# A change to a kernel

A Trainium2 kernel in raw Bass. Each change is traced through the code before it is run; then its result is given, and at the end why.

## The inputs

From the reference program:

~~~python
kernel_name = 'mk_xattn_ffn_d1_seqx_r8_6b2e9e'
~~~

The reference program's inputs, by name, type and shape:

~~~text
x: float32 [32, 128, 128]
ctx_1024: float32 [32, 128, 128]
L0_xattn_Wq: float32 [128, 128]
L0_xattn_bq: float32 [128]
L0_xattn_Wk: float32 [128, 128]
L0_xattn_bk: float32 [128]
L0_xattn_Wv: float32 [128, 128]
L0_xattn_bv: float32 [128]
L0_xattn_Wo: float32 [128, 128]
L0_xattn_bo: float32 [128]
L0_ffn_wqkv: float32 [2, 128, 1536]
L0_ffn_q_scale: float32 [2, 64]
L0_ffn_k_scale: float32 [2, 64]
L0_ffn_wo: float32 [2, 512, 128]
L0_ffn_ln_g: float32 [2, 128]
L0_ffn_ln_b: float32 [2, 128]
L0_ffn_w1: float32 [2, 128, 682]
L0_ffn_b1: float32 [2, 682]
L0_ffn_w2: float32 [2, 341, 128]
L0_ffn_b2: float32 [2, 128]
~~~

## The kernel

This version passes the check below. Parts that the changes do not touch are left out, as marked.

~~~python
from contextlib import ExitStack
import concourse.bass as bass
from concourse import mybir
fp32 = mybir.dt.float32
bf16 = mybir.dt.bfloat16
ALU = mybir.AluOpType
ACT = mybir.ActivationFunctionType
AX = mybir.AxisListType
LEAD = 4
class Signal:
    def __init__(self, sem, per):
        self.sem, self.per = sem, per
def after(signal, g, k=None):
    return (g + LEAD) * signal.per + (signal.per if k is None else k)
def pipeline(eng, step, count, lags):
    head = lags + lags % 2
    for t in range(head):
        step(t, t % 2, lambda lag, t=t: lag <= t)
    with eng.Fori(head // 2, count // 2) as pair:
        step(2 * pair, 0, lambda lag: True)
        step(2 * pair + 1, 1, lambda lag: True)
    for t in range(count, count + lags):
        step(t, t % 2, lambda lag, t=t: t - lag < count)
def build(nc, ins, out):
    x, ctx_in = ins["x"], ins["ctx_1024"]
    NS, T, D = x.shape
    HX, DX = 16, 8
    HL, DL = 8, 64
    LAYERS = ins["L0_ffn_wqkv"].shape[0]
    INNER = HL * DL
    HID = ins["L0_ffn_w2"].shape[1]
    NJ = (HID + 127) // 128
    REST = HID - 128 * (NJ - 1)
    CH = 4
    EPS = 1e-5
    SCALE_X = float(DX) ** -0.5
    SCALE_L = 8.0
    NG, GW, SLOTS = HX // 2, 2 * DX, 6
# ... lines 39 to 45 stand in the diff
            return ctx.enter_context(nc.sbuf_tensor(name, shape, dt))
        def signal(name, per=1):
            return Signal(ctx.enter_context(nc.semaphore(name)), per)
        x_all = sb("x_all", [128, NS, D])
        y_all = sb("y_all", [128, NS, D])
        ident = sb("ident", [128, 128])
        identb = sb("identb", [128, 128], bf16)
        shiftm = sb("shiftm", [128, 128])
        bandm = sb("bandm", [128, CH * 128], bf16)
        ropex = sb("ropex", [128, 2, DX])
        ropel = sb("ropel", [128, 4, DL])
        scales = sb("scales", [128, 4, DL])
        tab = sb("tab", [128, 4, DL])
        gmask = sb("gmask", [128, 2])
        selin = sb("selin", [3 * HX, HX])
        sel = sb("sel", [3 * HX, HX, 128], bf16)
        nhalf = sb("nhalf", [128, 2 * HL])
        wx_in = sb("wx_in", [128, 4, D])
        wx = sb("wx", [128, 4, D])
        biasx = sb("biasx", [128, 3 * D])
        box = sb("box", [128, D])
        wqkv = sb("wqkv", [128, 3 * INNER])
        wol = sb("wol", [128, INNER // 128, D])
        w1 = sb("w1", [128, 2 * HID])
        w2 = sb("w2", [128, NJ, D])
        b1 = sb("b1", [128, 2, NJ])
# ... lines 72 to 109 left out
        oT = sb("oT", [128, INNER])
# ... lines 111 to 113 left out
        ps = ctx.enter_context(nc.psum_tensor("ps", [128, 8, 512], fp32))
        S = lambda n: ctx.enter_context(nc.semaphore(n))
# ... lines 116 to 132 left out
        l_yb, l_ht, l_htc = signal("l_yb"), signal("l_ht"), signal("l_htc", 2)
        l_qk, l_vp = signal("l_qk"), signal("l_vp")
        l_raw, l_sq, l_v, l_ss, l_ssc, l_rn = (signal(n) for n in ("l_raw", "l_sq", "l_v", "l_ss", "l_ssc", "l_rn"))
        l_t2, l_t1, l_add, l_rot = signal("l_t2", 2), signal("l_t1"), signal("l_add"), signal("l_rot")
        l_qkt, l_qktc = signal("l_qkt"), signal("l_qktc")
        l_s, l_max, l_sub, l_exp, l_pt, l_ptc, l_pv, l_rsum, l_o = (
            signal(n, HL // CH) for n in ("l_s", "l_max", "l_sub", "l_exp", "l_pt", "l_ptc", "l_pv", "l_rsum", "l_o"))
        l_ot, l_otc, l_wo = signal("l_ot"), signal("l_otc"), signal("l_wo")
        y_attn = signal("y_attn")
# ... lines 142 to 161 left out
        def _(eng):
# ... lines 163 to 170 left out
            def load(t, p):
                eng.dma_start(x_all[:, bass.ds(t, 1), :], x[bass.ds(t, 1), :, :].rearrange("s t d -> t s d"))\
                   .then_inc(x_in[p], 16)
                eng.dma_start(ctxb[:, p:p + 1, :], ctx_in[bass.ds(t, 1), :, :].rearrange("s t d -> t s d"))\
# ... lines 175 to 177 left out
            with eng.Fori(1, NS // 2) as pair:
# ... lines 179 to 187 left out
            with eng.Fori(0, LAYERS) as layer:
                def of(name):
                    return ins["L0_ffn_" + name][bass.ds(layer, 1)]
                eng.wait_ge(l_qk.sem, after(l_qk, layer * NS - 1))
                settle(eng)
                eng.wait_ge(l_vp.sem, after(l_vp, layer * NS - 1))
                settle(eng)
                eng.wait_ge(l_wo.sem, after(l_wo, layer * NS - 1))
                settle(eng)
                eng.wait_ge(l_t1.sem, after(l_t1, layer * NS - 1))
                settle(eng)
                eng.dma_start(wqkv[:, :], of("wqkv").rearrange("a d n -> d (a n)")).then_inc(wl_in, 16)
                eng.dma_start(wol[:, :, :], of("wo").rearrange("a (c p) n -> p (a c) n", p=128)).then_inc(wl_in, 16)
# ... lines 201 to 206 left out
                eng.wait_ge(f_w1.sem, after(f_w1, layer * NS - 1))
                settle(eng)
                eng.wait_ge(f_w2.sem, after(f_w2, layer * NS - 1))
                settle(eng)
                eng.wait_ge(f_hid.sem, after(f_hid, layer * NS - 1))
                settle(eng)
                eng.wait_ge(f_tc.sem, after(f_tc, layer * NS - 1))
# ... lines 214 to 229 left out
            n = NS // OUT_CHUNKS
# ... lines 231 to 236 left out
        def _(eng):
# ... lines 238 to 241 left out
            for i in range(4):
                mm = eng.transpose(ps[:, 0, i * 128:(i + 1) * 128], wx_in[:, i, :], ident[:, :])
            mm.then_inc(setup_t, 1)
            eng.wait_ge(setup_e, 1)
            eng.wait_ge(setup_v, N_SETUP)
            def step_x(t, p, active):
# ... lines 248 to 260 left out
                def project_out():
                    g = t - X_OUT
                    bank1_read()
                    eng.wait_ge(x_o.sem, after(x_o, g))
                    eng.matmul(ps[:, 1, 384:512], oT[:, 0:128], wx[:, 3, :], start=True, stop=True)\
                       .then_inc(x_wo.sem, 1)
# ... lines 267 to 273 left out
                def project_qk():
                    g, b = t - X_PROJ, (p - X_PROJ) % 2
                    eng.wait_ge(x_trc.sem, after(x_trc, g))
                    eng.matmul(ps[:, 1, 0:128], hT[:, b, 0, :], wx[:, 0, :], start=True, stop=True)
                    eng.matmul(ps[:, 1, 128:256], hT[:, b, 1, :], wx[:, 1, :], start=True, stop=True)\
                       .then_inc(x_proj.sem, 1)
                def parts_T(i):
# ... lines 281 to 283 left out
                    for n in range(4):
                        mm = eng.matmul(ps[0:KG, 2 + i % 2, n * 128:(n + 1) * 128],
                                        parts[:, b, i // 2, (i % 2) * 4 + n, :, :].rearrange("p s d -> p (s d)"),
                                        identb[:, :], start=True, stop=True)
                    mm.then_inc(x_qkt.sem, 1)
                def scores(c):
# ... lines 290 to 292 left out
                    for n in range(2):
                        mm = eng.matmul(ps[:, 4 + c % 2, n * 256:(n + 1) * 256], qx[:, b, 2 * c + n, :],
                                        kx[:, b, 2 * c + n, :, :].rearrange("p a b -> p (a b)"), start=True, stop=True)
                    mm.then_inc(x_s.sem, 1)
# ... lines 297 to 345 left out
                if active(X_PARTS):
                    parts_T(0)
                    parts_T(1)
                if active(X_WEIGH):
                    scores_T(4)
                if active(X_PARTS):
                    project_v()
                if active(X_OUT):
                    project_out()
                if active(X_PROJ):
                    project_in()
                if active(X_PARTS):
                    parts_T(2)
                    parts_T(3)
                if active(X_WEIGH):
                    scores_T(5)
                if active(X_SCORE):
                    maxima_T()
                if active(X_PROJ):
                    project_qk()
            pipeline(eng, step_x, NS, X_Y)
            with eng.Fori(0, LAYERS) as layer:
                base = layer * NS
                def step_l(t, p, active):
                    def tokens_T():
# ... lines 371 to 376 stand in the diff
                        eng.wait_ge(l_htc.sem, after(l_htc, g))
                        eng.wait_ge(l_sq.sem, after(l_sq, g - 1))
                        for c in range(2):
                            mm = eng.matmul(ps[:, 1 + c, :], hT[:, b, 0, :], wqkv[:, c * INNER:(c + 1) * INNER],
                                            start=True, stop=True)
                        mm.then_inc(l_qk.sem, 1)
                    def project_v():
# ... lines 384 to 389 stand in the diff
                        g, b = base + t - L_SCORE, (p - L_SCORE) % 2
                        eng.wait_ge(l_rot.sem, after(l_rot, g))
                        eng.wait_ge(l_sub.sem, after(l_sub, g - 1))
                        for i in range(2 * INNER // 128):
                            mm = eng.transpose(ps[:, 4 + i // 4, (i % 4) * 128:(i % 4 + 1) * 128],
                                               rot[:, b, i * 128:(i + 1) * 128], ident[:, :])
                        mm.then_inc(l_qkt.sem, 1)
                    def scores():
                        g, b = base + t - L_SCORE, (p - L_SCORE) % 2
                        eng.wait_ge(l_qktc.sem, after(l_qktc, g))
                        for c in range(2):
                            eng.matmul(ps[:, 4 + c, :], identb[:, :], bandm[:, :], start=True, stop=True)
                        for h in range(HL):
                            r, c, s = DL * (h % 2), h % 2, h // 2
                            q = qkT[r:r + DL, b, s * 128:(s + 1) * 128]
                            k = qkT[r:r + DL, b, INNER + s * 128:INNER + (s + 1) * 128]
                            mm = eng.matmul(ps[:, 4 + c, s * 128:(s + 1) * 128], q, k,
                                            start=False, stop=True, skip_group_check=True)
                            if s == CH - 1:
                                mm.then_inc(l_s.sem, 1)
# ... lines 410 to 419 stand in the diff
                        mm.then_inc(l_pt.sem, 1)
                    def weigh(c):
                        g, b = base + t - L_WEIGH, (p - L_WEIGH) % 2
                        eng.wait_ge(l_ptc.sem, after(l_ptc, g, c + 1))
                        if c == 0:
                            eng.wait_ge(l_v.sem, after(l_v, g))
                        for s in range(CH):
                            mm = eng.matmul(ps[:, 6 + c, s * (DL + 1):(s + 1) * (DL + 1)],
# ... lines 428 to 470 stand in the diff
                        eng.wait_ge(f_yb.sem, after(f_yb, g))
                        eng.wait_ge(f_norm.sem, after(f_norm, g - 2))
                        eng.matmul(ps[:, 5 * b, 0:D // 2], shiftm[:, :], yb[:, b, D // 2:D], start=True, stop=True)\
                           .then_inc(f_sh.sem, 1)
                    def tokens_T():
                        g, b = base + t - F_NORM, (p - F_NORM) % 2
                        eng.wait_ge(f_norm.sem, after(f_norm, g))
                        eng.wait_ge(f_tc.sem, after(f_tc, g - 1))
                        eng.transpose(ps[:, 1, 0:128], xn[:, b, :], ident[:, :]).then_inc(f_t.sem, 1)
                    def expand():
                        g, b = base + t - F_UP, (p - F_UP) % 2
                        eng.wait_ge(f_tc.sem, after(f_tc, g))
                        eng.wait_ge(f_hid.sem, after(f_hid, g - 2))
                        for half, bank in ((1, 3 + 4 * b), (0, 2 + 4 * b)):
                            for j in range(NJ):
                                lo = half * HID + 128 * j
                                mm = eng.matmul(ps[0:rows(j), bank, j * 128:(j + 1) * 128],
                                                w1[:, lo:lo + rows(j)], hT[:, b, 0, :], start=True, stop=True)
                            mm.then_inc(f_w1.sem, 1)
                    def contract():
                        g, b = base + t - F_DOWN, (p - F_DOWN) % 2
                        eng.wait_ge(f_hid.sem, after(f_hid, g))
                        eng.wait_ge(y_in.sem, after(y_in, g + NS - 1))
                        for j in range(NJ):
                            k = rows(j) + (j == NJ - 1)
                            mm = eng.matmul(ps[:, 4, 0:128], hid[0:k, b, j, :], w2[0:k, j, :],
                                            start=(j == 0), stop=(j == NJ - 1))
                        mm.then_inc(f_w2.sem, 1)
                    if active(F_STAT):
                        shift()
                    if active(F_UP):
                        expand()
                    if active(F_DOWN):
                        contract()
# ... lines 505 to 510 stand in the diff
            begin(eng, x_trc, x_hi, x_qkc, x_toptc, x_exp, x_pvc, l_htc, l_raw, l_sq, l_v, l_qktc, l_exp, l_ptc, l_otc,
                  f_tc, f_gate)
            eng.wait_ge(setup_t, 1)
            eng.activation(wx[:, :, :].rearrange("p a b -> p (a b)"), ps[:, 0, :], ACT.Copy).then_inc(setup_e, 1)
            def step_x(t, p, active):
                def tokens_T():
                    g, b = t - X_PROJ, (p - X_PROJ) % 2
                    eng.wait_ge(x_tr.sem, after(x_tr, g))
                    eng.wait_ge(x_proj.sem, after(x_proj, g - 2))
                    eng.wait_ge(x_vproj.sem, after(x_vproj, g - 2))
                    eng.activation(hT[:, b, :, :].rearrange("p a b -> p (a b)"), ps[:, 1, 0:256], ACT.Copy)\
                       .then_inc(x_trc.sem, 1)
                def high_parts(i):
                    g, b = t - X_ROT, (p - X_ROT) % 2
                    eng.wait_ge(x_rot.sem, after(x_rot, g))
                    eng.wait_ge(x_qkt.sem, after(x_qkt, g - 2))
                    eng.activation(parts[:, b, i, :, HIGH[i], :],
                                   bc(rot[:, b, i * D:(i + 1) * D].rearrange("p (g d) -> p g d", d=GW).unsqueeze(2),
                                      [128, NG, 3, GW]), ACT.Copy).then_inc(x_hi.sem, 1)
                def parts_T(i, lag=X_PARTS):
                    g, b = t - lag, (p - lag) % 2
                    eng.wait_ge(x_qkt.sem, after(x_qkt, g, i + 1))
                    eng.wait_ge(x_st.sem, after(x_st, g - 2))
                    src = ps[0:KG, 2 + i % 2, :].rearrange("p (g t) -> p g t", t=128)
                    if i < 2:
                        eng.activation(qx[:, b, 4 * i:4 * i + 4, :], src, ACT.Copy).then_inc(x_qkc.sem, 1)
                    else:
                        n = 4 * (i - 2)
                        eng.activation(kx[:, b, n:n + 4, 0, :], src, ACT.Copy, scale=gmask[0:KG, 0:1])
                        eng.activation(kx[:, b, n:n + 4, 1, :], src, ACT.Copy, scale=gmask[0:KG, 1:2])\
                           .then_inc(x_qkc.sem, 1)
                def maxima_T():
# ... lines 543 to 545 left out
                    eng.activation(topT[:, :], ps[0:3 * HX, 0, 0:128], ACT.Copy).then_inc(x_toptc.sem, 1)
# ... lines 547 to 552 left out
                def outputs():
# ... lines 554 to 556 left out
                    for s in range(2):
                        own, other = slice(64 * s, 64 * (s + 1)), slice(64 * (1 - s), 64 * (2 - s))
                        for i, part in enumerate((own, other)):
                            eng.activation(ox[own, i, :], ps[part, 7, s * 128:(s + 1) * 128], ACT.Copy)\
# ... lines 561 to 576 left out
                if active(X_PROJ):
                    tokens_T()
# ... lines 579 to 584 left out
            pipeline(eng, step_x, NS, X_Y)
            with eng.Fori(0, LAYERS) as layer:
                base = layer * NS
                def step_l(t, p, active):
                    def tokens_T():
                        g, b = base + t - L_PROJ, (p - L_PROJ) % 2
                        eng.wait_ge(l_ht.sem, after(l_ht, g))
                        eng.wait_ge(l_vp.sem, after(l_vp, g - 2))
                        H = D // 2
                        eng.activation(hT[0:H, b, 0, :], ps[0:H, 0, 0:128], ACT.Copy).then_inc(l_htc.sem, 1)
                        eng.activation(hT[H:D, b, 0, 1:128], ps[H:D, 0, 0:127], ACT.Copy).then_inc(l_htc.sem, 1)
                    def prob_T(c):
                        g = base + t - L_WEIGH
                        eng.wait_ge(l_pt.sem, after(l_pt, g, c + 1))
                        eng.wait_ge(l_pv.sem, after(l_pv, g - 1, c + 1))
                        eng.activation(probT[:, c * CH:(c + 1) * CH, :].rearrange("p a b -> p (a b)"),
                                       ps[:, 6 + c, :], ACT.Copy).then_inc(l_ptc.sem, 1)
                    def raw_qk():
                        g, b = base + t - L_PROJ, (p - L_PROJ) % 2
                        eng.wait_ge(l_qk.sem, after(l_qk, g))
                        eng.wait_ge(l_t1.sem, after(l_t1, g - 2))
                        eng.wait_ge(l_t2.sem, after(l_t2, g - 2))
                        eng.activation(raw[:, b, :, :].rearrange("p a b -> p (a b)"),
                                       ps[:, 1:3, :].rearrange("p a b -> p (a b)"), ACT.Copy).then_inc(l_raw.sem, 1)
                    def square_qk():
                        g = base + t - L_PROJ
                        eng.wait_ge(l_ss.sem, after(l_ss, g - 1))
                        eng.activation(sq[:, :], ps[:, 1:3, :].rearrange("p a b -> p (a b)"), ACT.Square)\
                           .then_inc(l_sq.sem, 1)
                    def value():
                        g, b = base + t - L_ROT, (p - L_ROT) % 2
                        eng.wait_ge(l_vp.sem, after(l_vp, g))
                        eng.wait_ge(l_pv.sem, after(l_pv, g - 2))
                        eng.activation(vl[:, b, :, 0:DL], ps[:, 3, :].rearrange("p (h d) -> p h d", d=DL), ACT.Copy)\
                           .then_inc(l_v.sem, 1)
                    def qk_T():
                        g, b = base + t - L_SCORE, (p - L_SCORE) % 2
                        eng.wait_ge(l_qkt.sem, after(l_qkt, g))
                        eng.wait_ge(l_s.sem, after(l_s, g - 2))
                        eng.activation(qkT[:, b, :], ps[:, 4:6, :].rearrange("p a b -> p (a b)"), ACT.Copy)\
                           .then_inc(l_qktc.sem, 1)
                    def exps(c):
                        g, b = base + t - L_SCORE, (p - L_SCORE) % 2
                        eng.wait_ge(l_sub.sem, after(l_sub, g, c + 1))
# ... lines 629 to 658 stand in the diff
                        eng.wait_ge(f_t.sem, after(f_t, g))
                        eng.wait_ge(f_w1.sem, after(f_w1, g - 2))
                        eng.activation(hT[:, b, 0, :], ps[:, 1, 0:128], ACT.Identity, scale=lgb[:, 0:1],
                                       bias=lgb[:, 1:2]).then_inc(f_tc.sem, 1)
                    def gates():
                        g, b = base + t - F_UP, (p - F_UP) % 2
                        eng.wait_ge(f_w1.sem, after(f_w1, g, 1))
                        eng.wait_ge(f_hid.sem, after(f_hid, g - 2))
                        for j in range(NJ):
                            eng.activation(gate[0:rows(j), b, j, :], ps[0:rows(j), 3 + 4 * b, j * 128:(j + 1) * 128],
                                           ACT.Gelu, bias=b1[0:rows(j), 1, j:j + 1]).then_inc(f_gate.sem, 1)
                    if active(F_UP):
                        gates()
                    if active(F_NORM):
                        tokens_T()
                eng.wait_ge(wf_in, (layer + 1) * (16 * N_WF_IN))
                pipeline(eng, step_f, NS, F_DOWN)
        @block.vector
        def _(eng):
            begin(eng, x_stat, x_mv, x_ve, x_norm, x_bias, x_v, x_rot, x_rest, x_mid, x_lo, x_max, x_rsum, x_o, x_res,
                  x_stat2, x_mv2, x_ve2, y_in, l_ss, l_t1, l_add, l_rot, l_max, l_sub, l_rsum, l_o, y_attn,
                  f_stat, f_mv, f_ve, f_norm, f_hid)
            eng.memset(nhalf[:, :], -0.5).then_inc(setup_v, 1)
            eng.memset(vx[:, :, :, :], 0.0).then_inc(setup_v, 1)
            eng.wait_ge(setup_v, 2)
# ... lines 684 to 690 left out
            eng.tensor_copy(sel[:, :, :], bc(selin[:, :].unsqueeze(2), [3 * HX, HX, 128])).then_inc(setup_v, 1)
            eng.tensor_copy(bandm[:, :].rearrange("p (a b) -> p a b", a=CH),
                            bc(sq[:, 0:128].unsqueeze(1), [128, CH, 128])).then_inc(setup_v, 1)
            eng.wait_ge(setup_v, N_SETUP)
            def step_x(t, p, active):
                def stats(k):
                    g, b = t - X_STAT, (p - X_STAT) % 2
                    if k == 0:
                        eng.wait_ge(x_in[b], 8 * (g - b + 2))
                        settle(eng)
                        eng.bn_stats(st[:, b, 0, :], x_all[:, bass.ds(t, 1), :]).then_inc(x_stat.sem, 1)
# ... lines 702 to 705 left out
                    if k == 2:
                        eng.wait_ge(x_mv.sem, after(x_mv, g))
                        eng.wait_ge(x_rstd.sem, after(x_rstd, g - 2))
                        eng.tensor_scalar(ve[:, b, :], mv[:, b, 1:2], EPS, None, ALU.add).then_inc(x_ve.sem, 1)
                def normalise():
# ... lines 711 to 713 left out
                    eng.tensor_scalar(xn[:, b, :].unsqueeze(1), x_all[:, bass.ds(g, 1), :], mv[:, b, 0:1],
# ... lines 715 to 720 left out
                def bias_qk():
# ... lines 722 to 724 left out
                    eng.tensor_tensor(raw[:, 0, 0, 0:256], ps[:, 1, 0:256], biasx[:, 0:256], ALU.add)\
                       .then_inc(x_bias.sem, 1)
                def bias_v():
# ... lines 728 to 731 left out
                    for s in range(2):
                        lo = 64 * s
                        eng.tensor_tensor(vdiag[:, b, s, :, lo:lo + DX],
                                          ps[:, 1, 256 + lo:320 + lo].rearrange("p (h d) -> p h d", d=DX),
                                          biasx[:, 256 + lo:320 + lo].rearrange("p (h d) -> p h d", d=DX), ALU.add)\
                           .then_inc(x_v.sem, 1)
                def rotate():
# ... lines 739 to 741 left out
                    eng.tensor_tensor(rot[:, b, 0:256], t1[:, b, 0, 0:256], t2[:, b, 0, 0:256], ALU.add)\
# ... lines 743 to 750 left out
                def middle_parts(i):
                    g, b = t - X_ROT, (p - X_ROT) % 2
                    eng.wait_ge(x_rest.sem, after(x_rest, g))
                    eng.tensor_copy(parts[:, b, i, :, MID[i], :],
                                    bc(rest[:, i * D:(i + 1) * D].rearrange("p (g d) -> p g d", d=GW).unsqueeze(2),
# ... lines 756 to 775 left out
                def o_norm():
# ... lines 777 to 779 left out
                    eng.tensor_tensor(oT[:, 0:128], ox[:, 0, :], rsx[:, :], ALU.mult).then_inc(x_o.sem, 1)
                def residual():
# ... lines 782 to 785 left out
                    xi = x_all[:, bass.ds(g, 1), :]
                    eng.tensor_tensor(xi, ps[:, 1, 384:512].unsqueeze(1), xi, ALU.add).then_inc(x_res.sem, 1)
                def stats2(k):
                    g, b = t - X_Y, (p - X_Y) % 2
                    if k == 0:
                        eng.wait_ge(x_res.sem, after(x_res, g))
                        settle(eng)
                        eng.bn_stats(st2[:, b, :], x_all[:, bass.ds(g, 1), :]).then_inc(x_stat2.sem, 1)
# ... lines 794 to 797 left out
                    if k == 2:
                        eng.wait_ge(x_mv2.sem, after(x_mv2, g))
                        eng.wait_ge(x_rstd2.sem, after(x_rstd2, g - 2))
                        eng.tensor_scalar(ve2[:, b, :], mv2[:, b, 1:2], EPS, None, ALU.add).then_inc(x_ve2.sem, 1)
                def normalise_y():
                    g, b = t - X_Y, (p - X_Y) % 2
                    eng.wait_ge(x_rstd2.sem, after(x_rstd2, g))
                    eng.tensor_scalar(y_all[:, bass.ds(g, 1), :], x_all[:, bass.ds(g, 1), :],
# ... lines 806 to 849 left out
            pipeline(eng, step_x, NS, X_Y)
            with eng.Fori(0, LAYERS) as layer:
                base = layer * NS
# ... lines 853 to 858 left out
                def step_l(t, p, active):
                    flat = t1[:, 0, :, :].rearrange("p a b -> p (a b)")
                    def cosines():
                        g, b = base + t - L_ROT, (p - L_ROT) % 2
                        eng.wait_ge(l_raw.sem, after(l_raw, g))
                        eng.wait_ge(l_rot.sem, after(l_rot, g - 1))
                        eng.tensor_tensor(t1[:, 0, :, :].rearrange("p a (h d) -> p a h d", d=DL),
                                          raw[:, b, :, :].rearrange("p a (h d) -> p a h d", d=DL),
                                          bc(tab[:, 0:4:2, :].unsqueeze(2), [128, 2, HL, DL]), ALU.mult)\
                           .then_inc(l_t1.sem, 1)
                    def squares():
                        g, b = base + t - L_ROT, (p - L_ROT) % 2
                        eng.wait_ge(l_sq.sem, after(l_sq, g))
                        eng.wait_ge(l_ssc.sem, after(l_ssc, g - 2))
                        eng.tensor_reduce(ss[:, b, :], sq[:, :].rearrange("p (h d) -> p h d", d=DL), AX.X, ALU.add)\
                           .then_inc(l_ss.sem, 1)
                    def add_sines():
                        g, b = base + t - L_ROT, (p - L_ROT) % 2
                        eng.wait_ge(l_t1.sem, after(l_t1, g))
                        eng.wait_ge(l_t2.sem, after(l_t2, g))
                        eng.tensor_tensor(flat, flat, t2[:, b, :, :].rearrange("p a b -> p (a b)"), ALU.add)\
                           .then_inc(l_add.sem, 1)
                    def unit_norm():
                        g, b = base + t - L_ROT, (p - L_ROT) % 2
                        eng.wait_ge(l_add.sem, after(l_add, g))
                        eng.wait_ge(l_rn.sem, after(l_rn, g))
                        eng.wait_ge(l_qkt.sem, after(l_qkt, g - 2))
                        eng.tensor_tensor(rot[:, b, :].rearrange("p (h d) -> p h d", d=DL),
                                          flat.rearrange("p (h d) -> p h d", d=DL),
                                          bc(rn[:, b, :].unsqueeze(2), [128, 2 * HL, DL]), ALU.mult)\
                           .then_inc(l_rot.sem, 1)
                    def maxima(c):
                        g, b = base + t - L_SCORE, (p - L_SCORE) % 2
                        eng.wait_ge(l_s.sem, after(l_s, g, c + 1))
                        eng.tensor_reduce(top[:, b, c * CH:(c + 1) * CH],
                                          ps[:, 4 + c, :].rearrange("p (h k) -> p h k", k=128), AX.X, ALU.max)\
                           .then_inc(l_max.sem, 1)
                    def subtract(c):
                        g, b = base + t - L_SCORE, (p - L_SCORE) % 2
                        eng.wait_ge(l_max.sem, after(l_max, g, c + 1))
                        eng.wait_ge(l_pt.sem, after(l_pt, g - 2, c + 1))
                        eng.tensor_tensor(prob[:, b, c * CH:(c + 1) * CH, :],
                                          ps[:, 4 + c, :].rearrange("p (h k) -> p h k", k=128),
                                          bc(top[:, b, c * CH:(c + 1) * CH].unsqueeze(2), [128, CH, 128]),
                                          ALU.subtract).then_inc(l_sub.sem, 1)
                    def inv_sums(c):
                        g = base + t - L_WEIGH
                        o = ps[:, 6 + c, 0:CH * (DL + 1)].rearrange("p (h d) -> p h d", d=DL + 1)
                        eng.wait_ge(l_pv.sem, after(l_pv, g, c + 1))
                        eng.reciprocal(rsum[:, c * CH:(c + 1) * CH].unsqueeze(2), o[:, :, DL:DL + 1])\
                           .then_inc(l_rsum.sem, 1)
                    def o_norm(c):
                        g = base + t - L_WEIGH
                        o = ps[:, 6 + c, 0:CH * (DL + 1)].rearrange("p (h d) -> p h d", d=DL + 1)
                        eng.wait_ge(l_rsum.sem, after(l_rsum, g, c + 1))
                        eng.wait_ge(l_ot.sem, after(l_ot, g - 1))
                        eng.tensor_tensor(o_sb[:, :].rearrange("p (s c d) -> p c s d", c=2, d=DL)[:, c, :, :],
                                          o[:, :, 0:DL],
# ... lines 917 to 931 stand in the diff
                        subtract(0)
                        subtract(1)
                    if active(L_WEIGH):
                        inv_sums(0)
# ... lines 936 to 946 stand in the diff
                        g, b = base + t - F_STAT, (p - F_STAT) % 2
                        if k == 0:
                            eng.wait_ge(f_sh.sem, after(f_sh, g))
                            settle(eng)
                            eng.bn_stats(st[:, b, 0, :], yb[:, b, 0:H])
                            eng.bn_stats(st[:, b, 1, :], ps[:, 5 * b, 0:H]).then_inc(f_stat.sem, 1)
                        if k == 1:
                            eng.wait_ge(f_stat.sem, after(f_stat, g))
                            settle(eng)
                            eng.bn_aggr(mv[:, b, :], st[:, b, :, :].rearrange("p a b -> p (a b)"))\
                               .then_inc(f_mv.sem, 1)
                        if k == 2:
                            eng.wait_ge(f_mv.sem, after(f_mv, g))
                            eng.wait_ge(f_rstd.sem, after(f_rstd, g - 2))
                            eng.tensor_scalar(ve[:, b, :], mv[:, b, 1:2], EPS, None, ALU.add).then_inc(f_ve.sem, 1)
                    def normalise():
                        g, b = base + t - F_NORM, (p - F_NORM) % 2
                        eng.wait_ge(f_rstd.sem, after(f_rstd, g))
                        eng.wait_ge(f_t.sem, after(f_t, g - 2))
                        eng.tensor_scalar(xn[:, b, 0:H], yb[:, b, 0:H], mv[:, b, 0:1], rstd[:, b, :],
                                          ALU.subtract, ALU.mult).then_inc(f_norm.sem, 1)
                        eng.tensor_scalar(xn[:, b, H:D], ps[:, 5 * b, 0:H], mv[:, b, 0:1], rstd[:, b, :],
                                          ALU.subtract, ALU.mult).then_inc(f_norm.sem, 1)
                    def gated(j):
                        g, b = base + t - F_UP, (p - F_UP) % 2
# ... lines 972 to 976 left out
                        eng.scalar_tensor_tensor(hid[0:n, b, j, :], ps[0:n, 2 + 4 * b, j * 128:(j + 1) * 128],
                                                 b1[0:n, 0, j:j + 1], gate[0:n, b, j, :], ALU.add, ALU.mult)\
                           .then_inc(f_hid.sem, 1)
                    def residual():
                        g = base + t - F_DOWN
                        yi = y_all[:, bass.ds(t - F_DOWN, 1), :]
                        eng.wait_ge(f_w2.sem, after(f_w2, g))
                        eng.wait_ge(f_yb.sem, after(f_yb, g))
                        eng.tensor_tensor(yi, ps[:, 4, 0:128].unsqueeze(1), yi, ALU.add).then_inc(y_in.sem, 1)
# ... lines 986 to 999 left out
                pipeline(eng, step_f, NS, F_DOWN)
            n = NS // 4
            eng.wait_ge(y_in.sem, after(y_in, (LAYERS + 1) * NS - 1))
            for c in range(4):
                part = x_all[:, c * n:(c + 1) * n, :]
                eng.tensor_tensor(part, part, y_all[:, c * n:(c + 1) * n, :], ALU.add).then_inc(out_add, 1)
        @block.gpsimd
        def _(eng):
# ... lines 1008 to 1010 left out
            def step_x(t, p, active):
# ... lines 1012 to 1042 left out
                def add_bo():
                    g = t - X_ROT
                    xi = x_all[:, bass.ds(g, 1), :]
                    eng.wait_ge(x_norm.sem, after(x_norm, g))
                    eng.tensor_tensor(xi, xi, box[:, :].unsqueeze(1), ALU.add).then_inc(x_bo.sem, 1)
# ... lines 1048 to 1062 left out
            pipeline(eng, step_x, NS, X_Y)
            with eng.Fori(0, LAYERS) as layer:
                base = layer * NS
                def step_l(t, p, active):
                    def copy_y():
                        g, b = base + t - L_PROJ, (p - L_PROJ) % 2
                        eng.wait_ge(y_in.sem, after(y_in, g))
                        eng.wait_ge(l_ht.sem, after(l_ht, g - 2))
                        settle(eng)
                        eng.tensor_copy(yb[:, b:b + 1, :], y_all[:, bass.ds(t - L_PROJ, 1), :]).then_inc(l_yb.sem, 1)
                    def rotary():
                        g, b = base + t - L_ROT, (p - L_ROT) % 2
                        H2 = DL // 2
                        eng.wait_ge(l_raw.sem, after(l_raw, g))
                        eng.wait_ge(l_add.sem, after(l_add, g - 2))
                        r = raw[:, b, :, :].rearrange("p a (h d) -> p a h d", d=DL)
                        w = t2[:, b, :, :].rearrange("p a (h d) -> p a h d", d=DL)
                        for dst, src in ((slice(0, H2), slice(H2, DL)), (slice(H2, DL), slice(0, H2))):
                            eng.tensor_tensor(w[:, :, :, dst], r[:, :, :, src],
                                              bc(tab[:, 1:4:2, dst].unsqueeze(2), [128, 2, HL, H2]), ALU.mult)\
                               .then_inc(l_t2.sem, 1)
                    def inv_norm():
                        g, b = base + t - L_ROT, (p - L_ROT) % 2
                        eng.wait_ge(l_ss.sem, after(l_ss, g))
                        settle(eng)
                        eng.tensor_scalar(ssc[:, :], ss[:, b, :], 1e-24, 1.0, ALU.max, ALU.mult).then_inc(l_ssc.sem, 1)
                        eng.wait_ge(l_ssc.sem, after(l_ssc, g))
                        eng.wait_ge(l_rot.sem, after(l_rot, g - 2))
                        eng.tensor_tensor(rn[:, b, :], ssc[:, :], nhalf[:, :], ALU.pow).then_inc(l_rn.sem, 1)
                    if active(L_PROJ):
                        copy_y()
                    if active(L_ROT):
# ... lines 1095 to 1101 stand in the diff
                        eng.wait_ge(y_attn.sem, after(y_attn, g))
                        eng.wait_ge(f_norm.sem, after(f_norm, g - 2))
                        eng.wait_ge(f_sh.sem, after(f_sh, g - 2))
                        settle(eng)
                        eng.tensor_copy(yb[:, b:b + 1, :], y_all[:, bass.ds(t - F_STAT, 1), :]).then_inc(f_yb.sem, 1)
                    def inv_std():
                        g, b = base + t - F_STAT, (p - F_STAT) % 2
                        eng.wait_ge(f_ve.sem, after(f_ve, g))
                        eng.wait_ge(f_norm.sem, after(f_norm, g - 2))
                        eng.tensor_tensor(rstd[:, b, :], ve[:, b, :], nhalf[:, 0:1], ALU.pow).then_inc(f_rstd.sem, 1)
                    if active(F_STAT):
                        copy_y()
                        inv_std()
                pipeline(eng, step_f, NS, F_DOWN)
_INS = ["x", "ctx_1024", "L0_xattn_Wq", "L0_xattn_bq", "L0_xattn_Wk", "L0_xattn_bk", "L0_xattn_Wv", "L0_xattn_bv",
        "L0_xattn_Wo", "L0_xattn_bo", "L0_ffn_wqkv", "L0_ffn_q_scale", "L0_ffn_k_scale", "L0_ffn_wo", "L0_ffn_ln_g",
        "L0_ffn_ln_b", "L0_ffn_w1", "L0_ffn_b1", "L0_ffn_w2", "L0_ffn_b2"]
def constants(T, DX, HX, DL):
    import numpy as np
    f = np.float32
    ident = np.eye(128, dtype=f)
    shift = np.eye(128, k=1, dtype=f)
    i, j = np.arange(T)[:, None], np.arange(T)[None, :]
    band = np.where((i < j) | (i > j + 64), f(-1e30), f(0))
    t = np.arange(T, dtype=f)
    inv = (f(1.0) / f(10000.0) ** (np.arange(0, DX, 2, dtype=f) / f(DX))).astype(f)
# ... lines 1128 to 1135 left out
    base = (half + f(0.4 * DL)) / f(1.4 * DL)
# ... lines 1137 to 1159 left out
~~~

## The check

Each version is built for the chip and then run in the instruction-level simulator with its race detector on. The run must end, and the outputs must be finite and agree with the reference within bounds. A version can fail by a data race, a semaphore race, a deadlock, NaN or inf, wrong values, a read of memory that it has not written, or a refusal by the build. The simulator fills memory that was never written with NaN and refuses most reads of bytes that still belong to an earlier tile.

## Change 1, to the kernel above

~~~diff
--- before.py
+++ after.py
@@ -39,7 +39,7 @@
     KG = SLOTS * GW
     HIGH, MID, LOW = (slice(0, 3), slice(2, 5)), (slice(3, 6, 2), slice(0, 6, 5)), (4, 1)
     X_STAT, X_PROJ, X_ROT, X_PARTS, X_SCORE, X_WEIGH, X_OUT, X_Y = range(8)
-    L_PROJ, L_ROT, L_SCORE, L_WEIGH = range(4)
+    L_PROJ, L_ROT, L_SCORE, L_WEIGH, L_OUT = range(5)
     F_STAT, F_NORM, F_UP, F_DOWN = range(4)
     with ExitStack() as ctx:
         def sb(name, shape, dt=fp32):
@@ -371,6 +371,8 @@
                         g, b = base + t - L_PROJ, (p - L_PROJ) % 2
                         eng.wait_ge(l_yb.sem, after(l_yb, g))
                         eng.wait_ge(l_htc.sem, after(l_htc, g - 1))
+                        if active(L_OUT + 1):
+                            eng.wait_ge(y_attn.sem, after(y_attn, g - L_OUT - 1))
                         eng.transpose(ps[:, 0, 0:128], yb[:, b, :], ident[:, :]).then_inc(l_ht.sem, 1)
                     def project_qk():
                         g, b = base + t - L_PROJ, (p - L_PROJ) % 2
@@ -384,6 +386,7 @@
                         g, b = base + t - L_ROT, (p - L_ROT) % 2
                         eng.wait_ge(l_htc.sem, after(l_htc, g))
                         eng.wait_ge(l_v.sem, after(l_v, g - 1))
+                        eng.wait_ge(l_otc.sem, after(l_otc, g - 3))
                         eng.matmul(ps[:, 3, :], hT[:, b, 0, :], wqkv[:, 2 * INNER:3 * INNER],
                                    start=True, stop=True).then_inc(l_vp.sem, 1)
                     def qk_T():
@@ -410,10 +413,7 @@
                     def prob_T(c):
                         g, b = base + t - L_WEIGH, (p - L_WEIGH) % 2
                         eng.wait_ge(l_exp.sem, after(l_exp, g, c + 1))
-                        if c == 0:
-                            eng.wait_ge(l_otc.sem, after(l_otc, g - 1))
-                        else:
-                            eng.wait_ge(y_attn.sem, after(y_attn, g - 1))
+                        eng.wait_ge(l_o.sem, after(l_o, g - 1, c + 1))
                         for h in range(c * CH, (c + 1) * CH):
                             mm = eng.transpose(ps[:, 6 + c, (h % CH) * 128:(h % CH + 1) * 128],
                                                prob[:, b, h, :], ident[:, :])
@@ -428,43 +428,47 @@
                                             probT[:, c * CH + s, :], vl[:, b, 2 * s + c, :], start=True, stop=True)
                         mm.then_inc(l_pv.sem, 1)
                     def o_T():
-                        g = base + t - L_WEIGH
+                        g = base + t - L_OUT
                         eng.wait_ge(l_o.sem, after(l_o, g))
+                        if active(L_SCORE):
+                            eng.wait_ge(l_v.sem, after(l_v, g + 2))
                         for i in range(INNER // 128):
-                            mm = eng.transpose(ps[:, 6, i * 128:(i + 1) * 128],
+                            mm = eng.transpose(ps[:, 3, i * 128:(i + 1) * 128],
                                                o_sb[:, i * 128:(i + 1) * 128], ident[:, :])
                         mm.then_inc(l_ot.sem, 1)
                     def project_out():
-                        g = base + t - L_WEIGH
+                        g = base + t - L_OUT
                         eng.wait_ge(l_otc.sem, after(l_otc, g))
+                        if active(L_PROJ):
+                            eng.wait_ge(l_htc.sem, after(l_htc, g + L_OUT))
                         NB = INNER // 128
                         for i in range(NB):
-                            mm = eng.matmul(ps[:, 7, 0:128], oT[:, i * 128:(i + 1) * 128], wol[:, i, :],
+                            mm = eng.matmul(ps[:, 0, 128:256], oT[:, i * 128:(i + 1) * 128], wol[:, i, :],
                                             start=(i == 0), stop=(i == NB - 1))
                         mm.then_inc(l_wo.sem, 1)
+                    if active(L_PROJ):
+                        tokens_T()
                     if active(L_SCORE):
                         qk_T()
                     if active(L_WEIGH):
                         prob_T(0)
                         prob_T(1)
+                    if active(L_OUT):
+                        o_T()
                     if active(L_PROJ):
-                        tokens_T()
+                        project_qk()
                     if active(L_SCORE):
                         scores()
                     if active(L_WEIGH):
                         weigh(0)
                         weigh(1)
-                    if active(L_PROJ):
-                        project_qk()
-                    if active(L_WEIGH):
-                        o_T()
+                    if active(L_OUT):
+                        project_out()
                     if active(L_ROT):
                         project_v()
-                    if active(L_WEIGH):
-                        project_out()
                 eng.wait_ge(wl_in, (layer + 1) * (16 * N_WL))
                 eng.wait_ge(setup_v, N_SETUP)
-                pipeline(eng, step_l, NS, L_WEIGH)
+                pipeline(eng, step_l, NS, L_OUT)
                 def step_f(t, p, active):
                     def shift():
                         g, b = base + t - F_STAT, (p - F_STAT) % 2
@@ -505,6 +509,7 @@
                     if active(F_NORM):
                         tokens_T()
                 eng.wait_ge(wf_in, (layer + 1) * (16 * N_WF_IN))
+                eng.wait_ge(y_attn.sem, after(y_attn, base + NS - 1))
                 pipeline(eng, step_f, NS, F_DOWN)
         @block.scalar
         def _(eng):
@@ -629,30 +634,29 @@
                         s = prob[:, b, c * CH:(c + 1) * CH, :].rearrange("p a b -> p (a b)")
                         eng.activation(s, s, ACT.Exp, scale=SCALE_L).then_inc(l_exp.sem, 1)
                     def o_T():
-                        g = base + t - L_WEIGH
+                        g = base + t - L_OUT
                         eng.wait_ge(l_ot.sem, after(l_ot, g))
                         eng.wait_ge(l_wo.sem, after(l_wo, g - 1))
-                        eng.activation(oT[:, :], ps[:, 6, :], ACT.Copy).then_inc(l_otc.sem, 1)
+                        eng.activation(oT[:, :], ps[:, 3, :], ACT.Copy).then_inc(l_otc.sem, 1)
+                    if active(L_PROJ):
+                        tokens_T()
                     if active(L_SCORE):
                         qk_T()
                     if active(L_WEIGH):
                         prob_T(0)
                         prob_T(1)
+                    if active(L_OUT):
+                        o_T()
                     if active(L_PROJ):
-                        tokens_T()
+                        raw_qk()
+                        square_qk()
                     if active(L_SCORE):
                         exps(0)
                         exps(1)
-                    if active(L_PROJ):
-                        raw_qk()
-                    if active(L_WEIGH):
-                        o_T()
-                    if active(L_PROJ):
-                        square_qk()
                     if active(L_ROT):
                         value()
                 eng.wait_ge(shift_zero, layer + 1)
-                pipeline(eng, step_l, NS, L_WEIGH)
+                pipeline(eng, step_l, NS, L_OUT)
                 def step_f(t, p, active):
                     def tokens_T():
                         g, b = base + t - F_NORM, (p - F_NORM) % 2
@@ -917,15 +921,16 @@
                                           bc(rsum[:, c * CH:(c + 1) * CH].unsqueeze(2), [128, CH, DL]),
                                           ALU.mult).then_inc(l_o.sem, 1)
                     def residual():
-                        g = base + t - L_WEIGH
-                        yi = y_all[:, bass.ds(t - L_WEIGH, 1), :]
+                        g = base + t - L_OUT
+                        yi = y_all[:, bass.ds(t - L_OUT, 1), :]
                         eng.wait_ge(l_wo.sem, after(l_wo, g))
                         eng.wait_ge(l_yb.sem, after(l_yb, g))
-                        eng.tensor_tensor(yi, ps[:, 7, 0:128].unsqueeze(1), yi, ALU.add).then_inc(y_attn.sem, 1)
+                        eng.tensor_tensor(yi, ps[:, 0, 128:256].unsqueeze(1), yi, ALU.add).then_inc(y_attn.sem, 1)
                     if active(L_ROT):
                         squares()
                         cosines()
                         add_sines()
+                        unit_norm()
                     if active(L_SCORE):
                         maxima(0)
                         maxima(1)
@@ -936,11 +941,9 @@
                         inv_sums(1)
                         o_norm(0)
                         o_norm(1)
-                    if active(L_ROT):
-                        unit_norm()
-                    if active(L_WEIGH):
+                    if active(L_OUT):
                         residual()
-                pipeline(eng, step_l, NS, L_WEIGH)
+                pipeline(eng, step_l, NS, L_OUT)
                 def step_f(t, p, active):
                     H = D // 2
                     def stats(k):
@@ -1095,7 +1098,7 @@
                         rotary()
                         inv_norm()
                 eng.wait_ge(tab_ready, (layer + 1) * 4)
-                pipeline(eng, step_l, NS, L_WEIGH)
+                pipeline(eng, step_l, NS, L_OUT)
                 def step_f(t, p, active):
                     def copy_y():
                         g, b = base + t - F_STAT, (p - F_STAT) % 2
~~~

### Trace

1. Hunks in order.
 - Constants: `L_OUT` = 4 is added.
 - PE `tokens_T`: a wait on `y_attn` for g-5 if `active(5)`; bank 0, columns 0:128.
 - PE `project_v`: a wait on `l_otc` for g-3; bank 3.
 - PE `prob_T`: `l_otc`/`y_attn` g-1 waits replaced by `l_o` g-1, c+1; banks 6, 7.
 - PE `o_T`: lag 4, bank 6 to bank 3, wait on `l_v` g+2. `project_out`: lag 4, bank 7 to bank 0 columns 128:256, wait on `l_htc` g+4 if `active(L_PROJ)`. Call order changed, lags 4.
 - PE before `step_f`: wait on `y_attn` for base+NS-1.
 - ACT: `o_T` lag 4, reads bank 3; order changed.
 - DVE: `residual` lag 4, reads bank 0 columns 128:256; `unit_norm` moved up.
 - Pool: lags 4.

2. Pipeline counts. `head = lags + lags % 2` was 3+1 = 4 and is now 4+0 = 4. Head steps are t=0..3, the loop starts at pair 2 (t=4), and the tail is t=NS..NS+3. In the head `lag <= t` keeps `active(4)` false, so item 0 reaches L_OUT at t=4, in the loop. The tail finishes item NS-1 at t=NS+3. Every item gets each stage once on all four engines.

3. Is the `active(5)` wait right at first? At t=4, `active(5)` is True inside the loop, and g-5 = base-1, so the target is base-1+4+1 = base+4. For layer 0 that is 4, LEAD increments, the same convention as every g-1 wait at g=0; later layers have it from the previous layer. At t=5 it waits for residual(0), run at DVE step 4. It closes there.

4. Bank 3, PE writes against ACT reads. At step t, `o_T` (item t-4) waits `l_v` for t-2, the value read made at ACT step t-1; `project_v` (item t-1) waits `l_otc` for t-1-3 = t-4, the ACT read of `o_T`. At t=NS+1 the wait is for `l_v` NS-1, the last value read; from NS+2 `active(L_SCORE)` is false and nothing newer exists. Successive `o_T` writes in the tail are separated because `project_out` waits `l_otc` of the same item. Bank 3 is ordered through the tail.

5. Banks 6 and 7. `prob_T(c)` of item t-3 follows `l_o` (t-4, c+1), with target (t-4+4)*2+c+1, the DVE's last read of bank 6+c. `o_norm` still waits `l_ot` g-1 before overwriting `o_sb`. The removed waits guarded the `o_T` and `project_out` users of these banks, which have moved; bank 0 must get the `y_attn` guard from elsewhere.

6. Is there a wait cycle? PE step t starts with `tokens_T`, needing residual(t-5) from DVE step t-1. That needs `l_wo` (t-5), `l_pv` (t-4) and `l_ot` (t-5), all PE step t-1. PE `project_qk` needs `l_htc` (t), ACT's first operation. ACT `o_T` needs `l_ot`, issued by PE before `project_qk`. ACT `square_qk` needs `l_ss` (t-1), at the top of DVE step t. `exps` needs `l_sub` (t-2), after `scores`. `unit_norm` needs `l_rn` (t-1), from Pool step t, which needs `l_ss` already issued. `value` needs `l_vp` (t-1), PE's last instruction of step t, which awaits only `l_htc`, `l_v` (t-2) and `l_otc` (t-4). The chain moves forward in every step.

7. Bank 0, PE against ACT. `project_out` at step t waits `l_htc` g+4 = t, so ACT's reading of columns 0:128 is finished. In the tail no `tokens_T` exists, and step NS-1 already waited for `l_htc` NS-1. Ordered.

8. Bank 0, PE against DVE. Residual(g-1) reads `ps[:, 0, 128:256]`; `project_out` (g) overwrites the same columns. What orders them? For t<NS, `tokens_T` at step t waits `y_attn` for t-5, which is exactly g-1. This covers the loop, t=4 to NS-1.

9. The tail. At t=NS `if active(L_PROJ): tokens_T()` is false, since t-0<NS fails. The `y_attn` wait sits inside `tokens_T`, so it goes too. `project_out` with g=NS-4 then waits only `l_otc` (NS-4). The old `prob_T(1)` wait on `y_attn` g-1, which ran in the tail, is removed. Does another chain carry residual(NS-5)? DVE step NS-1 ends with `o_norm(0)`, `o_norm(1)` for NS-4, then `residual()` for NS-5. PE `o_T` waits `l_o` (NS-4), an instruction ahead of that residual, and completion of an earlier instruction says nothing of a later one. `qk_T` waits `l_rot` (NS-2) and `l_sub` (NS-3); `prob_T` waits `l_exp` (NS-3) and `l_o` (NS-4). All come from DVE work before the residual. ACT `o_T` waits `l_ot` and `l_wo` (g-1), both PE signals; its later `exps` does wait on DVE step NS, but after `o_T`, so `l_otc` does not carry it.

10. The last tail step, t=NS+3, is the simplest. PE runs only `o_T` and `project_out` for NS-1. It waits `l_o` (NS-1), incremented at DVE step NS+2, where residual(NS-2) follows. ACT adds `l_wo` (NS-2). Nothing mentions `y_attn` (NS-2) until `eng.wait_ge(y_attn.sem, after(y_attn, base + NS - 1))`, after the write. The read by DVE and the write by PE of the same 128 columns are unordered. In time the residual probably ends before four transposes and an ACT copy, but no semaphore says so. The Trainium skill's PSUM page (PSUM — Partial Sum Buffer) asks for semaphore guarding per bank and quadrant, the engines being independent.

11. Remaining places. The phase change is guarded: the `y_attn` wait before `step_f` covers bank 0 in `shift` and DVE reads of banks 4 to 7. `rot` and `rn` reuse still hold by `l_qkt` g-2 and `l_rot` g-2 after `unit_norm` moved. `ps[:, 0, 128:256]` lies in one bank, PE writes PSUM, and DVE takes one PSUM input, so operands are legal. `start` on bank 0 clears bits only; the transposed columns 0:128 are already read.

12. Weighing. No deadlock, wrong bank or illegal operand appears. The one fault is that `y_attn` g-1 is lost in tail steps NS to NS+3 between residual(g-1) reading and `project_out` (g) writing bank 0. The values would likely be right in time, but the missing order exists on every schedule, so the race detector is expected to report it in layer 0's tail: a data race.

Verdict before the run: it fails with a data race (chance of passing: 12 in 100).

### Result

The version failed with a data race.

~~~text
PsumBankConflict: PSUM bank conflict (core 0): PE WRITE(ps) and the earlier DVE READ(ps) both use PSUM bank 0, partitions 0-31, and nothing orders them: the earlier instruction is DVE instruction #1171 and engine PE is only synchronized with DVE instructions through #1170.
Prior Instruction I-4433 : DVE TensorTensor out=[dt.float32@y_all_set:R[DVE_tmp_4440][[4096, 128], [1, 128]]] in=[dt.float32@ps_set+128:[[4096, 128], [1, 128]], dt.float32@y_all_set:R[DVE_tmp_4440][[4096, 128], [1, 128]]] op=AluOpType.add  update:S[y_attn]++1
Current Instruction I-2004 :  PE Matmult wait:S[l_otc]>=R[PE_tmp_1936] out=[dt.float32@ps_set+128:[[4096, 128], [1, 128]]] in=[dt.float32@wol_set:[[512, 128], [1, 128]], dt.float32@oT_set:[[512, 128], [1, 128]]] start_tensor_calc=True stop_tensor_calc=False tile_size=(128, 128) tile_position=(0, 0) 
~~~

## Trying a fix

Steps 8 to 10 found it. I-4433, DVE #1171, is `residual` reading bank 0 from column 128; I-2004 is the next `project_out`'s first matmul. #1170 fits `o_norm(1)`, the last work `l_o` carries. `project_out` needs its own `y_attn` wait for g-1, tail included.

~~~diff
--- before.py
+++ after.py
@@ -442,4 +442,5 @@
                         if active(L_PROJ):
                             eng.wait_ge(l_htc.sem, after(l_htc, g + L_OUT))
+                        eng.wait_ge(y_attn.sem, after(y_attn, g - 1))
                         NB = INNER // 128
                         for i in range(NB):
~~~

Every overwrite of `ps[:, 0, 128:256]` now follows the previous item's DVE read, in the tail too. No wait cycle arises: `residual` for g-1 needs only `l_wo` for g-1 and older work, issued one PE step earlier. At g = base the target is already met by the lead or the previous layer. Banks 3, 6 and 7 recount as ordered. What remains is a fault hidden behind the first, perhaps in left-out lines, which seems unlikely. Chance of passing: 91 in 100.

The patched version passed the check.

The pass confirms that the added order closes the race and brings no deadlock in the simulator; the patched version was not run on a chip. The patch cures the fault: it names exactly the read that must end before the overwrite. In the loop it repeats what `tokens_T` already awaited; in the tail it gives up the unsafe overlap of `project_out` with the previous `residual`. The printed code shows no other place to mend.

## Why change 1 failed

The deciding rule is that two engines using one PSUM bank and quadrant need an order between them, as the message and the Trainium skill's PSUM page have it. Before the change, the wait of `prob_T(1)` on `y_attn` for g-1 ran in the tail as well and protected bank 7. That page reports `PSUM_COLLISION` and wrong reads on trn2 when such accesses overlap, so a chip is exposed; whether the timing overlaps was not run.

The trace in hindsight. The trace's forecast was right. Step 9 decided it, and the message bears out its pair, its bank and a gap of exactly one DVE instruction.

The message shows one pair only and gives no t. The tail steps NS to NS+3 have the gap by the code, and none of them was run separately. The pass of the patched version supports the closures of steps 4, 5, 6, 7 and 11 in the simulator. Step 10's estimate that the residual probably ends in time is a guess that no run shows.

To carry over. When a stage moves to another PSUM bank and its reuse wait sits in a different stage of the pipeline, run the drain steps by hand: a wait under the `active(...)` of a stage with a smaller lag vanishes there while the writer still runs. Check then whether the last signal the writer holds comes before or after the reader in the reader engine's program order.
